# A change to a kernel

A Trainium2 kernel in raw Bass for eight cores. Each change is traced through the code before it is run; then its result is given, and at the end why.

## The inputs

The reference program's inputs, by name, type and shape, before any split over the cores:

~~~text
x: float32 [8, 1024, 128]
adj: int32 [1024, 1024]
L0_gnn_Wq: float32 [128, 128]
L0_gnn_bq: float32 [128]
L0_gnn_Wk: float32 [128, 128]
L0_gnn_bk: float32 [128]
L0_gnn_Wv: float32 [128, 128]
L0_gnn_bv: float32 [128]
L0_gnn_Wo: float32 [128, 128]
L0_gnn_bo: float32 [128]
L0_gnn_gamma: float32 [128]
L0_gnn_beta: float32 [128]
L1_gnn_W: float32 [128, 128]
L1_gnn_a: float32 [256, 1]
L2_gnn_wq: float32 [128, 128]
L2_gnn_bq: float32 [128]
L2_gnn_wk: float32 [128, 128]
L2_gnn_bk: float32 [128]
L2_gnn_wv: float32 [128, 128]
L2_gnn_bv: float32 [128]
L2_gnn_wo: float32 [128, 128]
L2_gnn_bo: float32 [128]
L3_gnn_W: float32 [8, 128, 16]
L3_gnn_a_src: float32 [8, 16]
L3_gnn_a_dst: float32 [8, 16]
L3_gnn_beta_tilde: float32 []
L3_gnn_W_out: float32 [128, 128]
~~~

## The kernel

This version passes the check below. Parts that the changes do not touch are left out, as marked.

~~~python
from contextlib import ExitStack
import numpy as np
import concourse.bass as bass
from concourse import mybir
F32 = mybir.dt.float32
F32R = mybir.dt.float32r
BF16 = mybir.dt.bfloat16
I32 = mybir.dt.int32
ACT = mybir.ActivationFunctionType
ALU = mybir.AluOpType
AX = mybir.AxisListType
P = 128
B, N, D = 8, 1024, 128
T = N // P
HALF = 512
NH = N // HALF
H0, DH0 = 4, 32
H3, DH3 = 8, 16
SLOT3 = 32
SCALE = 1.0 / float(np.sqrt(DH0))
E_HI, E_LO = float(np.exp(10.0)), float(np.exp(-10.0))
BIG = 1e38
FLOOR = -1e30
ALPHA = 0.2
PRIOR_EPS = 1e-6
LN_EPS = 1e-5
EXP_AND_LN = 6
RING = 6
UNITS0 = 2 * NH * T
CHUNKS0 = NH * T
CAPPED = range(7, 28, 4)
O0_AT = 24
PREPARE_AT = 3
MASK_AHEAD = 3
EDGES_AT = 4
EDGES_EARLY = 3
UNITS2 = T * H0
EARLY_HEADS = 1
WARM = 4
COPY_LAG, T_LAG, VALUES_LAG = 2, 1, 1
PT_RING = 8
CHUNKS3 = H3 * T // 4
REFILL = 3
SHARED = (3, 5, 9, 12)
G0_DONE = 13
FACTORS_SPREAD = (2, 3, 0, 1, 7, 4, 5, 6)
ROW_TILE = 32
FACTORS_KEPT = (3, 7, 2, 6)
def by_gpsimd(n):
    return (2, 3) if n in SHARED else (3,)
POOL_ORDER = [(n, k) for n in range(CHUNKS3) for k in by_gpsimd(n)]
VECTOR_ORDER = [(0, 2), (1, 2), (0, 0), (0, 1), (1, 0), (1, 1)]
# ... lines 53 to 57 left out
def tiles_until(order, n):
    return 1 + max(at for at, (m, _) in enumerate(order) if m <= n)
WQ, WK, WV, WO = 0, 1, 2, 3
WOUT3 = 8
MATRICES = ["L0_gnn_Wq", "L0_gnn_Wk", "L0_gnn_Wv", "L0_gnn_Wo", "L2_gnn_wq", "L2_gnn_wk", "L2_gnn_wv",
            "L2_gnn_wo", "L3_gnn_W_out"]
COLS = ["L0_gnn_bq", "L0_gnn_bk", "L2_gnn_bq", "L2_gnn_bk"]
ROWS = ["L0_gnn_bv", "L0_gnn_bo", "L0_gnn_gamma", "L0_gnn_beta", "L2_gnn_bv", "L2_gnn_bo",
        "L1_gnn_a", "L3_gnn_a_src", "L3_gnn_a_dst"]
SQUARE = len(MATRICES)
BV0, BO0, GAMMA, BETA, BV2, BO2, A1, _, A3_SRC, A3_DST = range(10)
SIGNALS = (
# ... lines 70 to 86 left out
    def __init__(self, eng, sem):
        self.eng, self.sem, self.n = eng, sem, 0
    def __call__(self, ins):
        self.n += 1
        ins.then_inc(self.sem, 1)
        self.eng.wait_ge(self.sem, self.n)
def blocks(ap):
    return ap.rearrange("p (t d) -> p t d", d=P)
def spread(ap, n):
    return ap.unsqueeze(2).broadcast_to((ap.shape[0], ap.shape[1], n))
def repeat(ap, n):
    return ap.unsqueeze(1).broadcast_to((ap.shape[0], n, ap.shape[1]))
def build(nc, a, out):
    with ExitStack() as ctx:
        def sb(name, shape, dt=F32):
            return ctx.enter_context(nc.sbuf_tensor(name, shape, dt))
        def sem(name):
            return ctx.enter_context(nc.semaphore(name))
# ... lines 105 to 115 left out
        ident = sb("ident", [P, P])
# ... lines 117 to 122 left out
        pick_q = sb("pick_q", [P, H0, 6, DH0], F32R)
        amax = sb("amax", [P, 8])
        xin = sb("xin", [P, N])
        xs = sb("xs", [P, N])
        hn = sb("hn", [P, N])
# ... lines 128 to 135 left out
        empty_row = mask_free[0:1, N:2 * N]
        scratch = pair[:, 1, :]
        cn3 = hn[:]
        v3 = sb("v3", [P, T, H3, SLOT3])
        bnst = sb("bnst", [P, T, 6])
        mv = sb("mv", [P, T, 2])
        veps, lnv, isd, nwt, rstd = (sb(n, [P, T]) for n in ("veps", "lnv", "isd", "nwt", "rstd"))
        dmax1 = sb("dmax1", [P, 2])
        small1 = sb("small1", [P, 4, T])
        small2 = sb("small2", [P, 3, UNITS2])
        dm1, c1, d1, rz1 = (small1[:, i, :] for i in range(4))
        v1 = pair[:].rearrange("p a (t c) -> p (a t) c", c=256)
        tiles1 = [ring[:, i, :] for i in range(RING)] + [xin[:], vn[:]]
# ... lines 149 to 158 left out
        with nc.sbuf_tensor("kq0", [P, 2, N], F32) as kq0:
            k0T, q0T = kq0[:, 0, :], kq0[:, 1, :]
        with (nc.sbuf_tensor("parts", [P, 4, N], F32R) as parts,
              nc.sbuf_tensor("stacks", [P, 2 * H0, N], F32R) as stacks):
# ... lines 163 to 167 left out
        psum = ctx.enter_context(nc.psum_tensor("psum", [P, 3, N], F32))
        acc = ctx.enter_context(nc.psum_tensor("acc", [P, NH, HALF], F32))
        def slot0(u):
            return (u if u < O0_AT else u + 1) % 3
        slot = [psum[:, i, :] for i in range(3)]
        def cap(u):
            return pair[:, 0, CAPPED.index(u) % 2 * HALF:(CAPPED.index(u) % 2 + 1) * HALF]
        def stack_at(i, h, of_q):
            return slot[(2 + 2 * h + of_q) % 3][:, i * HALF:(i + 1) * HALF]
        def stacked(i, h):
            return i * H0 + h + 1
        def tile3(n, k):
            if k in by_gpsimd(n):
                return pool_ring3[POOL_ORDER.index((n, k)) % len(pool_ring3)]
            return ring3[VECTOR_ORDER.index((n, k)) % len(ring3)]
# ... lines 183 to 189 left out
        S = {name: sem(name) for name in SIGNALS.split()}
# ... lines 191 to 194 left out
        def _(sp):
            for i in range(NH):
                cs = slice(i * HALF, (i + 1) * HALF)
                sp.dma_start(xin[:, cs], a["x"][:, cs]).then_inc(S[f"x_in{i}"], 16)
            sp.wait_ge(S["x_in1"], 16)
            for c in range(T):
                sp.dma_start(edge[:, c, :].bitcast(I32), a["adjT"][c * P:(c + 1) * P, :]).then_inc(adjT_in[c], 16)
            sp.dma_start(wT[:, 4:SQUARE, :], a["matrices"][:, 4:SQUARE, :]).then_inc(S["weights_in"], 16)
            sp.dma_start(w1[:, 0:P], a["L1_gnn_W"]).then_inc(S["weights_in"], 16)
            sp.dma_start(w3[:, 0:P], a["L3_gnn_W"]).then_inc(S["weights_in"], 16)
            sp.dma_start(beta3[:, 0:1], a["L3_gnn_beta_tilde"].broadcast_to((P, 1))).then_inc(S["weights_in"], 16)
            for c in range(T):
                if c >= 2:
                    sp.wait_ge(S["maskN_ready"], c - 1)
                sp.dma_start(adj_stage[:, c % 2, :].bitcast(I32),
                             a["adj"][c * P:(c + 1) * P, :]).then_inc(adj_in[c % 2], 16)
            for i in range(NH):
                cs = slice(i * HALF, (i + 1) * HALF)
                sp.wait_ge(S["x_done"], i + 1)
                sp.dma_start(out[:, cs], xs[:, cs]).then_inc(S["x_stored"], 16)
            sp.wait_ge(S["x_stored"], NH * 16)
        n_weights = 16 * 4
        @block.gpsimd
        def _(pool):
            pool.memset(ident[:], 0.0).then_inc(S["pool_link"], 1)
            pool.wait_ge(S["pool_link"], 1)
            pool.affine_select(out=ident[:], in_=ident[:], compare_op=ALU.not_equal, fill=1.0, base=0,
                               pattern=[[-1, P]], channel_multiplier=1).then_inc(S["pool_link"], 1)
            pool.memset(ones[:], 1.0)
            pool.memset(onesB[:], 1.0)
            pool.memset(pick_k[:].bitcast(F32), 0.0)
            pool.memset(pick_q[:].bitcast(F32), 0.0).then_inc(S["pool_link"], 1)
            pool.wait_ge(S["pool_link"], 3)
            pool.tensor_copy(identB[:], ident[:])
            for picked, at in ((pick_k, 1), (pick_k, 3), (pick_q, 2), (pick_q, 3)):
                last = pool.tensor_copy(picked[:, :, at, :], ident[:].rearrange("p (h f) -> p h f", h=H0))
            last.then_inc(S["consts"], 1)
            pool.wait_ge(S["hT_psum"], 2)
            pool.tensor_scalar(hn[:], hn[:], 0.0, None, ALU.max).then_inc(S["pool_link"], 1)
            pool.wait_ge(S["pool_link"], 4)
            pool.wait_ge(S["rows_in"], 16)
            pool.tensor_tensor(blocks(hn[:]), blocks(hn[:]), repeat(rows[:, BO0, :], T), ALU.add)
            pool.tensor_tensor(blocks(xin[:]), blocks(xin[:]), repeat(rows[:, BETA, :], T),
                               ALU.add).then_inc(S["biased"], 1)
            def upper_bound(u):
                half, c = u // 2 // T, u // 2 % T
                if half == 0:
                    pool.wait_ge(S["mask0_ready"], c + 1)
                if CAPPED.index(u) >= 2:
                    pool.wait_ge(S["p0_ready"], CAPPED[CAPPED.index(u) - 2] + 1)
                pool.tensor_scalar(cap(u), maskB[:, c, half * HALF:(half + 1) * HALF], E_HI, E_LO, ALU.add,
                                   ALU.max).then_inc(S["cap_ready"], 1)
            for m in range(CHUNKS0):
                for u in (2 * m + 4, 2 * m + 5):
                    if u in CAPPED:
                        upper_bound(u)
                if m % T and m < CHUNKS0 - 1:
                    half = slice(m // T * HALF, (m // T + 1) * HALF)
                    pool.wait_ge(S["ctx0_read"], m + 1)
                    if m % T > 1:
                        pool.wait_ge(S["ctx0_added"], m - m // T - 1)
                    pool.tensor_tensor(ctx0[:, half], ctx0[:, half], part0[:, m % 2, :],
                                       ALU.add).then_inc(S["ctx0_added"], 1)
            pool.wait_ge(S["s0_ready"], UNITS0)
            for c in range(T):
                if c == 1:
                    pool.wait_ge(S["h_ready"], 6)
                pool.wait_ge(adj_in[c % 2], 16 * (c // 2 + 1))
                pool.tensor_scalar(maskB[:, c, :], adj_stage[:, c % 2, :].bitcast(I32), 0.0, -BIG, ALU.is_equal,
                                   ALU.mult).then_inc(S["maskN_ready"], 1)
            pool.wait_ge(S["maskN_ready"], T)
            pool.memset(v3[:], 0.0).then_inc(S["v3_zero"], 1)
            pool.wait_ge(S["h_ready"], 6)
            pool.tensor_tensor(blocks(xs[:]), blocks(xs[:]), repeat(rows[:, BO2, :], T),
                               ALU.add).then_inc(S["biased"], 1)
            for c in range(T):
                pool.wait_ge(S["g_ready"], c + 1)
                pool.tensor_tensor(edge[:, c, :], edge[:, c, :], mask1[:, c, :], ALU.mult).then_inc(S["edge_ready"], 1)
            pool.wait_ge(S["edge_ready"], T)
            for n in range(CHUNKS3):
                for k in by_gpsimd(n):
                    tile = tile3(n, k)
                    pool.wait_ge(S["t3_ready"], POOL_ORDER.index((n, k)) + 1)
                    pool.tensor_tensor(tile, tile, edge[:, n % T, :], ALU.mult).then_inc(S["p3_pool"], 1)
        @block.tensor
        def _(pe):
            mm = nc.tensor.matmul
            def transpose_blocks(dst, src):
                for t in range(T):
                    last = nc.tensor.transpose(dst[:, t * P:(t + 1) * P], src[:, t * P:(t + 1) * P], ident[:])
                return last
            def transpose_half(dst, src, i):
                for t in range(i * T // 2, (i + 1) * T // 2):
                    last = nc.tensor.transpose(dst[:, t * P:(t + 1) * P], src[:, t * P:(t + 1) * P], ident[:])
                return last
            def keep_clock(dst, products):
                for _ in range(products):
                    mm(dst, ident[:], ident[:], start=True, stop=True)
            def h_transposed(layer, i, dst):
                pe.wait_ge(S["h_ready"], 2 * layer + i + 1)
                transpose_half(dst, hx, i).then_inc(S["hT_psum"], 1)
            def project_T(layer, dst, w, i):
                pe.wait_ge(S["hT_ready"], 2 * layer + i + 1)
                return mm(dst[:, i * HALF:(i + 1) * HALF], w, hT[:, i * HALF:(i + 1) * HALF],
                          start=True, stop=True)
            def project_rows(dst, lhs, w, i):
                for t in range(i * T // 2, (i + 1) * T // 2):
                    last = mm(dst[:, t * P:(t + 1) * P], lhs[:, t * P:(t + 1) * P], w, start=True, stop=True)
                return last
            def project_values(k):
                for i in range(2):
                    last = project_rows(acc[:].rearrange("p i c -> p (i c)"), hT, wT[:, 4 * k + WV, :], i)
                last.then_inc(S["v_psum"], 1)
# ... lines 308 to 321 left out
            def first_projections():
                values = acc[:].rearrange("p i c -> p (i c)")
                h_transposed(0, 0, slot[2])
                pe.wait_ge(S["weights0_in"], 2 * 16)
                for i in range(NH):
                    project_T(0, slot[0], wT[:, WK, :], i).then_inc(S["k_psum"], 1)
                    project_T(0, slot[1], wT[:, WQ, :], i).then_inc(S["q_psum"], 1)
                    if i == 0:
                        h_transposed(0, 1, slot[2])
                    last = project_rows(values, hT, wT[:, WV, :], i)
                last.then_inc(S["v_psum"], 1)
            def queries_keys():
                for i in range(NH):
                    h_transposed(2, i, slot[2])
                    if i == 1:
                        stack_heads(0, range(EARLY_HEADS, H0))
                    project_T(2, slot[0], wT[:, 4 + WK, :], i).then_inc(S["k_psum"], 1)
                    project_T(2, slot[1], wT[:, 4 + WQ, :], i).then_inc(S["q_psum"], 1)
                    if i == 0:
                        keep_clock(slot[2][:, HALF:HALF + P], WARM)
                        stack_heads(0, range(EARLY_HEADS))
                project_values(1)
                stack_heads(1)
            def layer0():
                def scores(n):
                    half, c = n // T, n % T
                    cols_q = slice(half * HALF, (half + 1) * HALF)
                    if 2 * n == O0_AT + 2:
                        pe.wait_ge(S["o0_read"], 1)
                    if n >= 1:
                        pe.wait_ge(S["e0_done"], 2 * n if 2 * n == O0_AT else 2 * n - 1)
                    dst = [slot[slot0(2 * n + h // 2)][:, h % 2 * HALF:(h % 2 + 1) * HALF] for h in range(H0)]
                    for h in range(H0):
                        hs = slice(h * DH0, (h + 1) * DH0)
                        last = mm(dst[h], k0T[hs, c * P:(c + 1) * P], q0T[hs, cols_q],
                                  start=True, stop=2 * n + h // 2 in CAPPED)
                    if half == 0:
                        pe.wait_ge(S["mask0_ready"], c + 1)
                    for u in (2 * n, 2 * n + 1):
                        if u in CAPPED:
                            continue
                        for i in range(2):
                            last = mm(dst[u % 2 * 2 + i], identB[:], maskB[:, c, cols_q], start=False, stop=True)
                        last.then_inc(S["s0_ready"], 2 if u + 1 in CAPPED else 1)
                def values(m):
                    c = m % T
                    pe.wait_ge(S["p0_ready"], 2 * m + 2)
                    if m == 0:
                        pe.wait_ge(S["v_ready"], 1)
                    for k, read, done in ((1, "z0_read", "z0_done"), (0, "ctx0_read", "pv0_done")):
                        if m >= 1:
                            pe.wait_ge(S[read], m)
                        for h in range(H0):
                            lhs = vn[:, c * P + h * DH0:c * P + (h + 1) * DH0] if k == 0 else ones[:, 0:DH0]
                            last = mm(acc[h * DH0:(h + 1) * DH0, k, :], lhs,
                                      ring[:, (2 * m + h // 2) % RING, (h % 2) * HALF:(h % 2 + 1) * HALF],
                                      start=True, stop=True)
                        last.then_inc(S[done], 1)
                pe.wait_ge(S["k0_ready"], NH)
                pe.wait_ge(S["q0_ready"], NH)
                for n in range(CHUNKS0):
                    scores(n)
                    if 2 * n + 2 == O0_AT:
                        pe.wait_ge(S["ctx0_added"], T - 1)
                        pe.wait_ge(S["ctx0_read"], T)
                        pe.wait_ge(S["e0_done"], O0_AT - 2)
                        project_rows(slot[O0_AT % 3], ctx0, wT[:, WO, :], 0).then_inc(S["o0_psum"], 1)
                    if n:
                        values(n - 1)
                values(CHUNKS0 - 1)
                pe.wait_ge(S["ctx0_read"], CHUNKS0)
                pe.wait_ge(S["ctx0_added"], CHUNKS0 - NH - 1)
                for t in range(T // 2, T):
                    bs, of_half = slice(t * P, (t + 1) * P), slice(t * P - HALF, (t + 1) * P - HALF)
                    mm(slot[0][:, bs], ctx0[:, bs], wT[:, WO, :], start=True, stop=False)
                    last = mm(slot[0][:, bs], part0[:, (CHUNKS0 - 1) % 2, of_half], wT[:, WO, :],
                              start=False, stop=True)
                last.then_inc(S["o0_psum"], 1)
# ... lines 400 to 430 left out
                def scores(w):
                    blk, h = w // H0, w % H0
                    if w >= 2:
                        pe.wait_ge(S["nm2_ready"], w - 1)
                    for i in range(NH):
                        cs = slice(i * HALF, (i + 1) * HALF)
                        last = mm(slot[1 - w % 2][:, cs], qs[:, h, blk * P:(blk + 1) * P], ks[:, h, cs],
                                  start=True, stop=True)
                    last.then_inc(S["s2_ready"], 1)
                def transposed(w):
                    pe.wait_ge(S["p2_ready"], w + 1)
                    for i, copied in enumerate(("t2_even", "t2_odd")):
                        if w:
                            pe.wait_ge(S[copied], w)
                        transpose_half(slot[2], ring[:, w % RING, :], i).then_inc(S["t2_psum"], 1)
# ... lines 446 to 471 left out
                def degrees(i):
                    for c in range(T):
                        last = mm(slot[2][0:1, i * HALF:(i + 1) * HALF], onesB[:],
                                  mask1[:, c, i * HALF:(i + 1) * HALF], start=(c == 0), stop=(c == T - 1))
                    last.then_inc(S["degree_psum"], 1)
# ... lines 477 to 507 left out
                def row_factor(h, dst, i, group):
                    rs, cs = slice(group * ROW_TILE, (group + 1) * ROW_TILE), slice(i * HALF, (i + 1) * HALF)
                    at = group * ROW_TILE + h
                    return mm(dst[i], ident[rs, at:at + 1].broadcast_to((ROW_TILE, P)), tB[rs, cs],
                              start=True, stop=True)
                def row_factors(heads, dsts):
                    for at, (h, dst) in enumerate(zip(heads, dsts)):
                        for i in range(NH):
                            last = row_factor(h, dst, i, (2 * at + i) % 4)
                        last.then_inc(S["r3_psum"], 1)
# ... lines 518 to 574 left out
        def _(act):
            link = Links(act, S["act_link"])
            go = nc.scalar.activation
            act.dma_start(wT[:, 0:4, :], a["matrices"][:, 0:4, :]).then_inc(S["weights0_in"], 16)
            with nc.allow_non_contiguous_dma("a few columns, once"):
                act.dma_start(cols[:], a["columns"]).then_inc(S["weights0_in"], 16)
            act.add_instruction(mybir.InstLoadActFuncSet(act_func_set_id=EXP_AND_LN,
                                                         name=nc.get_next_instruction_name(),
                                                         engine=mybir.EngineType.Activation))
            isds = [0]
            def inverse_deviation(i):
                ts = slice(i * T // 2, (i + 1) * T // 2)
                isds[0] += 1
                act.wait_ge(S["var_ready"], isds[0])
                link(go(lnv[:, ts], veps[:, ts], ACT.Ln))
                go(isd[:, ts], lnv[:, ts], ACT.Exp, scale=-0.5).then_inc(S["isd_ready"], 1)
            def h_transposed(layer, halves=range(2), at=0):
                for i in halves:
                    act.wait_ge(S["hT_psum"], 2 * layer + i + 1)
                    cs = slice(i * HALF, (i + 1) * HALF)
                    src = acc[:, i, :] if layer == 1 else slot[at][:, cs]
                    go(hT[:, cs], src, ACT.Relu, accum_out=hsum[:, i:i + 1]).then_inc(S["hT_ready"], 1)
            def keys0(i):
                cs = slice(i * HALF, (i + 1) * HALF)
                act.wait_ge(S["k_psum"], i + 1)
                go(k0T[:, cs], slot[0][:, cs], ACT.Identity, bias=cols[:, 1:2]).then_inc(S["k0_ready"], 1)
            def upper_parts(i):
                cs = slice(i * HALF, (i + 1) * HALF)
                act.wait_ge(S["k_psum"], NH + i + 1)
                go(k_parts[:, 0, cs], slot[0][:, cs], ACT.Identity, bias=cols[:, 3:4]).then_inc(S["k_hi"], 1)
                act.wait_ge(S["q_psum"], NH + i + 1)
                go(q_parts[:, 0, cs], slot[1][:, cs], ACT.Identity, bias=cols[:, 2:3]).then_inc(S["q_hi"], 1)
            def stacked_keys(i, heads=range(H0)):
                cs = slice(i * HALF, (i + 1) * HALF)
                for h in heads:
                    act.wait_ge(S["stack_psum"], 2 * stacked(i, h) - 1)
                    go(ks[:, h, cs], stack_at(i, h, 0), ACT.Copy).then_inc(S["k_stacked"], 1)
            def softplus():
                act.wait_ge(S["beta_e"], 1)
                link(go(beta3[:, 1:2], beta3[:, 1:2], ACT.Exp, scale=-1.0))
                go(beta3[:, 1:2], beta3[:, 1:2], ACT.Ln, bias=1.0).then_inc(S["beta_ready"], 1)
            def layer0():
                def weights(u):
                    act.wait_ge(S["s0_ready"], u + 1)
                    if u >= RING:
                        act.wait_ge(S["pv0_done"], (u - RING) // 2 + 1)
                    go(ring[:, u % RING, :], slot[slot0(u)], ACT.Exp, scale=SCALE).then_inc(S["e0_done"], 1)
                def inverse_sums(m):
                    act.wait_ge(S["z0_done"], m + 1)
                    if m >= 2:
                        act.wait_ge(S["ctx0_read"], m - 1)
                    go(rzs[:, m % 2, :], acc[:, 1, :], ACT.Ln).then_inc(S["z0_read"], 1)
                    act.wait_ge(S["z0_read"], m + 1)
                    go(rzs[:, m % 2, :], rzs[:, m % 2, :], ACT.Exp, scale=-1.0).then_inc(S["rz0_ready"], 1)
                def edge_mask(c):
                    act.wait_ge(S["edge_relu"], c + 1)
                    go(mask1[:, c, :], edge[:, c, :], ACT.Sign).then_inc(S["mask1_ready"], 1)
                for n in range(CHUNKS0):
                    if n >= 2:
                        inverse_sums(n - 2)
                    weights(2 * n)
                    if EDGES_AT < n <= EDGES_AT + T:
                        edge_mask(n - EDGES_AT - 1)
                    if n == PREPARE_AT + 1:
                        softplus()
                    if n == O0_AT // 2 + 2:
                        inverse_deviation(0)
                    weights(2 * n + 1)
                inverse_sums(CHUNKS0 - 2)
                inverse_deviation(0)
                inverse_sums(CHUNKS0 - 1)
            def edge_powers(chunks):
                for c in chunks:
                    act.wait_ge(S["mask1_ready"], c + 1)
                    link(go(edge[:, c, :], edge[:, c, :], ACT.Ln, scale=amax[:, 3:4], bias=amax[:, 4:5]))
                    go(edge[:, c, :], edge[:, c, :], ACT.Exp, scale=beta3[:, 2:3]).then_inc(S["g_ready"], 1)
            def layer1():
                edge_powers(range(1, EDGES_EARLY))
                act.wait_ge(S["s1_shifted"], 1)
                go(tB[:, 0:HALF], tA[:, 0:HALF], ACT.Exp, scale=-(1 - ALPHA)).then_inc(S["r1_ready"], 1)
                act.wait_ge(S["dm1_ready"], 1)
                go(c1, dm1, ACT.Exp, scale=1 - ALPHA)
                go(d1, dm1, ACT.Exp, scale=ALPHA).then_inc(S["c1_ready"], 1)
                act.wait_ge(S["s1_shifted"], 2)
                go(tB[:, HALF:N], tA[:, HALF:N], ACT.Exp, scale=-(1 - ALPHA)).then_inc(S["r1_ready"], 1)
                edge_powers(range(EDGES_EARLY, T))
                def negative(i):
                    cs = slice(i * HALF, (i + 1) * HALF)
                    act.wait_ge(S["neg1_ready"], i + 1)
                    go(tC[:, cs], tC[:, cs], ACT.Exp).then_inc(S["e1_ready"], 1)
                negative(0)
                inverse_deviation(0)
                h_transposed(2, [0], at=2)
                negative(1)
                upper_parts(0)
                inverse_deviation(1)
                stacked_keys(0, range(EARLY_HEADS))
                h_transposed(2, [1], at=2)
                stacked_keys(0, range(EARLY_HEADS, H0))
                upper_parts(1)
            def layer2():
                def weights(w):
                    act.wait_ge(S["nm2_ready"], w + 1)
                    go(ring[:, w % RING, :], ring[:, w % RING, :], ACT.Exp, scale=-1.0,
                       bias=nm2[:, w:w + 1], accum_out=z2[:, w:w + 1]).then_inc(S["p2_ready"], 1)
                def copy_odd(w):
                    act.wait_ge(S["t2_psum"], 2 * w + 2)
                    if w >= PT_RING:
                        act.wait_ge(S["pv2_done"], (w - PT_RING) // H0 + 1)
                    go(pT[w % PT_RING][:, HALF:N], slot[2][:, HALF:N], ACT.Copy).then_inc(S["t2_odd"], 1)
# ... lines 685 to 688 left out
                for w in range(UNITS2 - COPY_LAG, UNITS2):
                    copy_odd(w)
                for i in range(2):
                    cs = slice(i * HALF, (i + 1) * HALF)
                    act.wait_ge(S["rzT2_psum"], i + 1)
                    go(tC[:, cs], slot[0][:, cs], ACT.Copy).then_inc(S["rzT2_ready"], 1)
                for i in range(2):
                    inverse_deviation(i)
                act.wait_ge(S["nm2_ready"], UNITS2)
                for i in range(2):
                    cs = slice(i * HALF, (i + 1) * HALF)
                    act.wait_ge(S["degree_psum"], i + 1)
                    go(empty_row[:, cs], slot[2][0:1, cs], ACT.Relu, scale=-1.0,
                       bias=1.0).then_inc(S["empty_ready"], 1)
            def layer3():
                for i in range(2):
                    cs = slice(i * HALF, (i + 1) * HALF)
                    act.wait_ge(S["s3_shifted"], i + 1)
                    go(tB[:, cs], tA[:, cs], ACT.Exp, scale=-(1 - ALPHA)).then_inc(S["r3_ready"], 1)
                act.wait_ge(S["dm3_ready"], 1)
                go(c3, dm3, ACT.Exp, scale=1 - ALPHA)
                go(d3, dm3, ACT.Exp, scale=ALPHA).then_inc(S["c3_ready"], 1)
                def keep_factors(h, src):
                    act.wait_ge(S["r3_psum"], FACTORS_SPREAD.index(h) + 1)
                    go(fac3[h], src, ACT.Copy).then_inc(S["fac3_ready"], 1)
# ... lines 714 to 742 left out
                    act.wait_ge(S["cT3_psum"], i + 1)
                    go(tA[:, cs], slot[2][:, cs], ACT.Copy).then_inc(S["cT3_ready"], 1)
            act.wait_ge(S["x_in1"], 16)
            act.dma_start(rows[:].rearrange("p r c -> p (r c)"),
                          a["rows"].broadcast_to((P, (A3_DST + 1) * P))).then_inc(S["rows_in"], 16)
            for i in range(NH):
                inverse_deviation(i)
                h_transposed(0, [i], at=2)
                if i == 0:
                    act.wait_ge(S["weights0_in"], 2 * 16)
            for i in range(NH):
                keys0(i)
            layer0()
            h_transposed(1, [0])
            inverse_deviation(1)
            inverse_deviation(1)
            act.wait_ge(S["beta_e"], 2)
            act.wait_ge(S["adjf"], 1)
            edge_powers(range(1))
            h_transposed(1, [1])
            layer1()
            stacked_keys(1)
            layer2()
            h_transposed(3)
            layer3()
        @block.vector
        def _(v):
            link = Links(v, S["dve_link"])
            isds = [0]
            def half_blocks(i):
                return range(T) if i is None else range(i * T // 2, (i + 1) * T // 2)
            def block_stats(i, src):
                for t in half_blocks(i):
                    last = v.bn_stats(bnst[:, t, :], src[:, t * P:(t + 1) * P])
                link(last)
            def norm_stats(i, src):
                block_stats(i, src)
                half_stats(i)
            def half_stats(i):
                ts = half_blocks(i)
                for t in ts:
                    last = v.bn_aggr(mv[:, t, :], bnst[:, t, :])
                link(last)
                cs = slice(ts[0], ts[-1] + 1)
                v.tensor_scalar(veps[:, cs], mv[:, cs, 1], LN_EPS, None, ALU.add).then_inc(S["var_ready"], 1)
            def inverse_std(i):
                ts = half_blocks(i)
                cs = slice(ts[0], ts[-1] + 1)
                isds[0] += 1
                v.wait_ge(S["isd_ready"], isds[0])
                link(v.tensor_tensor(nwt[:, cs], isd[:, cs], isd[:, cs], ALU.mult))
                link(v.scalar_tensor_tensor(out=nwt[:, cs], in0=nwt[:, cs], scalar=-0.5, in1=veps[:, cs],
                                            op0=ALU.mult, op1=ALU.mult))
                link(v.scalar_tensor_tensor(out=rstd[:, cs], in0=nwt[:, cs], scalar=1.5, in1=isd[:, cs],
                                            op0=ALU.add, op1=ALU.mult))
            def norm_apply(i, dst, src):
                inverse_std(i)
                for t in half_blocks(i):
                    bs = slice(t * P, (t + 1) * P)
                    last = v.tensor_scalar(dst[:, bs], src[:, bs], mv[:, t, 0:1], rstd[:, t:t + 1],
                                           ALU.subtract, ALU.mult)
                return last
            def values(k):
                v.wait_ge(S["v_psum"], k + 1)
                if k == 0:
                    v.wait_ge(S["rows_in"], 16)
                v.tensor_tensor(blocks(vn[:]), blocks(acc[:].rearrange("p i c -> p (i c)")),
                                repeat(rows[:, (BV0, BV2)[k], :], T), ALU.add).then_inc(S["v_ready"], 1)
            def layer0_mask(c):
                v.wait_ge(adjT_in[c], 16)
                v.tensor_scalar(maskB[:, c, :], edge[:, c, :].bitcast(I32), 0.0, -BIG, ALU.is_equal,
                                ALU.mult).then_inc(S["mask0_ready"], 1)
            def queries0(i):
                cs = slice(i * HALF, (i + 1) * HALF)
                v.wait_ge(S["weights0_in"], 2 * 16)
                v.wait_ge(S["q_psum"], i + 1)
                v.tensor_scalar(q0T[:, cs], slot[1][:, cs], cols[:, 0:1], None, ALU.add).then_inc(S["q0_ready"], 1)
            def lower_parts(i):
                cs = slice(i * HALF, (i + 1) * HALF)
                for parts, src, col, hi, done in ((k_parts, slot[0], 3, "k_hi", "k_split"),
                                                  (q_parts, slot[1], 2, "q_hi", "q_split")):
                    v.wait_ge(S[hi], i + 1)
                    v.scalar_tensor_tensor(out=parts[:, 1, cs], in0=src[:, cs], scalar=cols[:, col:col + 1],
                                           in1=parts[:, 0, cs].bitcast(F32), op0=ALU.add,
                                           op1=ALU.subtract).then_inc(S[done], 1)
            def stacked_queries(i, heads=range(H0)):
                cs = slice(i * HALF, (i + 1) * HALF)
                for h in heads:
                    v.wait_ge(S["stack_psum"], 2 * stacked(i, h))
                    v.tensor_copy(qs[:, h, cs], stack_at(i, h, 1)).then_inc(S["q_stacked"], 1)
            def edges_as_floats(c):
                v.tensor_scalar(edge[:, c, :], edge[:, c, :].bitcast(I32), 0.0, 0.0, ALU.max, ALU.max,
                                accum_out=largest[:, c:c + 1]).then_inc(S["edge_relu"], 1)
# ... lines 836 to 849 left out
            def softplus_start():
                link(v.tensor_scalar(beta3[:, 1:2], beta3[:, 0:1], -1.0, None, ALU.mult))
                v.tensor_scalar(beta3[:, 3:4], beta3[:, 0:1], 0.0, None, ALU.max)
                link(v.tensor_tensor(beta3[:, 1:2], beta3[:, 1:2], beta3[:, 0:1], ALU.max))
                v.sem_inc(S["beta_e"], 1)
            def softplus_end():
                v.wait_ge(S["beta_ready"], 1)
                v.tensor_tensor(beta3[:, 2:3], beta3[:, 1:2], beta3[:, 3:4], ALU.add).then_inc(S["beta_e"], 1)
            def layer0():
                def clip(u):
                    v.wait_ge(S["e0_done"], u + 1)
                    tile = ring[:, u % RING, :]
                    if u in CAPPED:
                        heads = tile.rearrange("p (h q) -> p h q", h=2)
                        v.wait_ge(S["cap_ready"], CAPPED.index(u) + 1)
                        v.scalar_tensor_tensor(out=heads, in0=heads, scalar=E_LO, in1=repeat(cap(u), 2),
                                               op0=ALU.max, op1=ALU.min).then_inc(S["p0_ready"], 1)
                    else:
                        v.tensor_scalar(tile, tile, E_LO, E_HI, ALU.max, ALU.min).then_inc(S["p0_ready"], 1)
                def scale(m):
                    v.wait_ge(S["rz0_ready"], m + 1)
                    v.wait_ge(S["pv0_done"], m + 1)
                    half = slice(m // T * HALF, (m // T + 1) * HALF)
                    if m % T and m >= 2 and (m - 2) % T:
                        v.wait_ge(S["ctx0_added"], (m - 2) - (m - 2) // T)
                    dst = part0[:, m % 2, :] if m % T else ctx0[:, half]
                    v.tensor_tensor(dst, acc[:, 0, :], rzs[:, m % 2, :], ALU.mult).then_inc(S["ctx0_read"], 1)
                def residual(i):
                    cs = slice(i * HALF, (i + 1) * HALF)
                    v.wait_ge(S["biased"], 1)
                    v.wait_ge(S["o0_psum"], i + 1)
                    link(v.tensor_tensor(tA[:, cs], slot[O0_AT % 3 if i == 0 else 0][:, cs], hn[:, cs], ALU.add))
                    v.sem_inc(S["o0_read"], 1)
                def centre(i):
                    for t in half_blocks(i):
                        bs = slice(t * P, (t + 1) * P)
                        last = v.scalar_tensor_tensor(out=tA[:, bs], in0=tA[:, bs], scalar=mv[:, t, 0:1],
                                                      in1=rows[:, GAMMA, :], op0=ALU.subtract, op1=ALU.mult)
                    link(last)
                def scale_and_add(i):
                    inverse_std(i)
                    for t in half_blocks(i):
                        bs = slice(t * P, (t + 1) * P)
                        last = v.scalar_tensor_tensor(out=xs[:, bs], in0=tA[:, bs], scalar=rstd[:, t:t + 1],
                                                      in1=xin[:, bs], op0=ALU.mult, op1=ALU.add)
                    link(last)
                for n in range(CHUNKS0):
# ... lines 897 to 922 left out
                    if n == EDGES_AT + T:
                        v.wait_ge(S["edge_relu"], T)
                        v.tensor_reduce(amax[:, 0:1], largest[:], AX.X, ALU.max).then_inc(S["amax_t"], 1)
                scale(CHUNKS0 - 2)
                scale(CHUNKS0 - 1)
                norm_apply(0, hx, xs).then_inc(S["h_ready"], 1)
                residual(1)
                v.wait_ge(S["amax_tr"], 1)
                v.tensor_reduce(amax[0:1, 1:2], slot[0][0:1, 0:P], AX.X, ALU.max).then_inc(S["amax_row"], 1)
                norm_stats(1, tA)
                centre(1)
# ... lines 934 to 937 left out
                link(v.reciprocal(amax[:, 3:4], amax[:, 2:3]))
                v.tensor_scalar(amax[:, 4:5], amax[:, 3:4], PRIOR_EPS, None, ALU.mult).then_inc(S["adjf"], 1)
                v.wait_ge(S["d1_psum"], 1)
                v.tensor_reduce(dmax1[:, 0:1], slot[1][:, 0:HALF], AX.X, ALU.max)
                norm_apply(1, hx, xs).then_inc(S["h_ready"], 1)
            def layer1():
                v.wait_ge(S["d1_psum"], 2)
# ... lines 945 to 947 left out
                for i in range(2):
                    cs = slice(i * HALF, (i + 1) * HALF)
                    v.wait_ge(S["s1_psum"], i + 1)
                    v.tensor_scalar(tA[:, cs], slot[2][:, cs], dmax1[:, 0:1], -100.0, ALU.add,
                                    ALU.max).then_inc(S["s1_shifted"], 1)
                v.wait_ge(S["v1_psum"], 1)
                view = psum[:, 0:2, :].rearrange("p s (k c) -> p (s k) c", c=256)
                v.tensor_scalar(dm1, view[:, :, P], dmax1[:, 0:1], None, ALU.subtract).then_inc(S["dm1_ready"], 1)
                v.wait_ge(S["c1_ready"], 1)
                v.tensor_copy(v1[:, :, P], d1)
                v.tensor_tensor(v1[:, :, 0:P], view[:, :, 0:P], spread(d1, P), ALU.mult)
                v.wait_ge(S["r1_ready"], 2)
                for c in range(T):
                    v.wait_ge(S["mask1_ready"], c + 1)
                    v.scalar_tensor_tensor(out=tiles1[c], in0=tB[:], scalar=c1[:, c:c + 1],
                                           in1=mask1[:, c, :], op0=ALU.max, op1=ALU.mult).then_inc(S["p1_ready"], 1)
                for i in range(2):
                    cs, ts = slice(i * HALF, (i + 1) * HALF), slice(i * T // 2, (i + 1) * T // 2)
# ... lines 966 to 978 left out
            def layer2():
                def row_max(w):
                    v.wait_ge(S["s2_ready"], w + 1)
                    v.wait_ge(S["maskN_ready"], w // H0 + 1)
                    if w >= RING:
                        v.wait_ge(S["t2_psum"], 2 * (w - RING + 1))
                    v.tensor_tensor_reduce(out=ring[:, w % RING, :], in0=slot[1 - w % 2], in1=maskB[:, w // H0, :],
                                           scale=-SCALE, scalar=-FLOOR, op0=ALU.add, op1=ALU.min,
                                           accum_out=nm2[:, w:w + 1]).then_inc(S["nm2_ready"], 1)
                def copy_even(w):
                    v.wait_ge(S["t2_psum"], 2 * w + 1)
                    if w >= PT_RING:
                        v.wait_ge(S["pv2_done"], (w - PT_RING) // H0 + 1)
                    v.tensor_copy(pT[w % PT_RING][:, 0:HALF], slot[2][:, 0:HALF]).then_inc(S["t2_even"], 1)
# ... lines 993 to 1014 left out
                for i in range(2):
                    norm_apply(i, hx, xs).then_inc(S["h_ready"], 1)
            def layer3():
                for i in range(2):
# ... lines 1019 to 1022 left out
                v.tensor_scalar(diag3[:], ident[:, 0:H3], dmax3[:, 0:1], None,
                                ALU.mult).then_inc(S["dmax3_ready"], 1)
                v.wait_ge(S["s3_psum"], 1)
                for i in range(2):
                    cs = slice(i * HALF, (i + 1) * HALF)
                    v.tensor_scalar(tA[:, cs], slot[2][:, cs], dmax3[:, 0:1], -100.0, ALU.add,
                                    ALU.max).then_inc(S["s3_shifted"], 1)
                v.wait_ge(S["v3_psum"], 1)
                view = psum[:, 0:2, :].rearrange("p s (k c) -> p (s k) c", c=256)
# ... lines 1032 to 1039 left out
                v.wait_ge(S["c3_ready"], 1)
                v.tensor_scalar(nc3, c3, -1.0, None, ALU.mult).then_inc(S["nc3_ready"], 1)
                v.wait_ge(S["v3_zero"], 1)
                v.tensor_copy(v3[:, :, :, DH3], d3)
                d3w = spread(d3.rearrange("p t h -> p (t h)"), DH3).rearrange("p (t h) f -> p t h f", h=H3)
                v.tensor_tensor(v3[:, :, :, 0:DH3], view[:, :, 0:P].rearrange("p t (h f) -> p t h f", h=H3), d3w,
                                ALU.mult).then_inc(S["v3_ready"], 1)
                def normalise(g, i):
                    ts = half_blocks(i)
                    ws = slice(4 * ts[0], 4 * ts[-1] + 4)
                    nat = sums3_nat[g].rearrange("p (w c) -> p w c", c=SLOT3)
                    link(v.reciprocal(rz3[:, g, ws], nat[:, ws, DH3]))
                    dst = blocks(cn3)[:, ts[0]:ts[-1] + 1, g * 64:g * 64 + 64]
                    return v.tensor_tensor(dst.rearrange("p t (h f) -> p t h f", h=4),
                                           nat[:, ws, 0:DH3].rearrange("p (t h) f -> p t h f", h=4),
                                           spread(rz3[:, g, ws], DH3).rearrange("p (t h) f -> p t h f", h=4), ALU.mult)
                for at, (n, k) in enumerate(VECTOR_ORDER):
# ... lines 1057 to 1066 left out
                    v.scalar_tensor_tensor(out=tile3(n, k), in0=slot[k], scalar=c3[:, c, h:h + 1],
                                           in1=edge[:, c, :], op0=ALU.max, op1=ALU.mult).then_inc(S["p3_ready"], 1)
                    if (n, k) == (CHUNKS3 - 1, 1):
                        v.wait_ge(S["on3_psum"], 1)
# ... lines 1071 to 1075 left out
                for i in range(2):
                    cs = slice(i * HALF, (i + 1) * HALF)
                    v.wait_ge(S["o3_psum"], i + 1)
                    v.tensor_tensor(xs[:, cs], xs[:, cs], slot[0][:, cs], ALU.add).then_inc(S["x_done"], 1)
            v.wait_ge(S["x_in0"], 16)
            norm_stats(0, xin)
            v.wait_ge(S["x_in1"], 16)
            block_stats(1, xin)
            norm_apply(0, hx, xin).then_inc(S["h_ready"], 1)
            half_stats(1)
            norm_apply(1, hx, xin).then_inc(S["h_ready"], 1)
            queries0(0)
            layer0_mask(0)
            queries0(1)
            values(0)
            layer0()
# ... lines 1092 to 1112 left out
def kernel(**inputs):
# ... lines 1114 to 1117 left out
    aps = {name: nc.dram_tensor(f"in_{name}", value.shape, mybir.dt.from_np(value.dtype), kind="ExternalInput").ap()
           for name, value in per_core[0].items()}
    out = nc.dram_tensor("out_0", (P, N), F32, kind="ExternalOutput").ap()
# ... lines 1121 to 1126 left out
~~~

## The check

Each version is built for the chip and then run in the instruction-level simulator with its race detector on. The run must end, and the outputs must be finite and agree with the reference within bounds. A version can fail by a data race, a semaphore race, a deadlock, NaN or inf, wrong values, a read of memory that it has not written, or a refusal by the build. The simulator fills memory that was never written with NaN and refuses most reads of bytes that still belong to an earlier tile.

## Change 1, to the kernel above

~~~diff
--- before.py
+++ after.py
@@ -139,7 +139,7 @@
         v3 = sb("v3", [P, T, H3, SLOT3])
         bnst = sb("bnst", [P, T, 6])
         mv = sb("mv", [P, T, 2])
-        veps, lnv, isd, nwt, rstd = (sb(n, [P, T]) for n in ("veps", "lnv", "isd", "nwt", "rstd"))
+        rstd, minus_half = (sb(n, [P, T]) for n in ("rstd", "minus_half"))
         dmax1 = sb("dmax1", [P, 2])
         small1 = sb("small1", [P, 4, T])
         small2 = sb("small2", [P, 3, UNITS2])
@@ -216,19 +216,29 @@
         n_weights = 16 * 4
         @block.gpsimd
         def _(pool):
-            pool.memset(ident[:], 0.0).then_inc(S["pool_link"], 1)
-            pool.wait_ge(S["pool_link"], 1)
-            pool.affine_select(out=ident[:], in_=ident[:], compare_op=ALU.not_equal, fill=1.0, base=0,
-                               pattern=[[-1, P]], channel_multiplier=1).then_inc(S["pool_link"], 1)
+            link = Links(pool, S["pool_link"])
+            isds = [0]
+            def inverse_deviation(i):
+                ts = slice(i * T // 2, (i + 1) * T // 2)
+                isds[0] += 1
+                pool.wait_ge(S["var_ready"], isds[0])
+                link(pool.tensor_scalar(rstd[:, ts], mv[:, ts, 1], LN_EPS, None, ALU.add))
+                pool.tensor_tensor(rstd[:, ts], rstd[:, ts], minus_half[:, ts],
+                                   ALU.pow).then_inc(S["isd_ready"], 1)
+            link(pool.memset(ident[:], 0.0))
+            link(pool.affine_select(out=ident[:], in_=ident[:], compare_op=ALU.not_equal, fill=1.0, base=0,
+                                    pattern=[[-1, P]], channel_multiplier=1))
+            pool.memset(minus_half[:], -0.5)
             pool.memset(ones[:], 1.0)
             pool.memset(onesB[:], 1.0)
             pool.memset(pick_k[:].bitcast(F32), 0.0)
-            pool.memset(pick_q[:].bitcast(F32), 0.0).then_inc(S["pool_link"], 1)
-            pool.wait_ge(S["pool_link"], 3)
+            link(pool.memset(pick_q[:].bitcast(F32), 0.0))
             pool.tensor_copy(identB[:], ident[:])
             for picked, at in ((pick_k, 1), (pick_k, 3), (pick_q, 2), (pick_q, 3)):
                 last = pool.tensor_copy(picked[:, :, at, :], ident[:].rearrange("p (h f) -> p h f", h=H0))
             last.then_inc(S["consts"], 1)
+            for i in range(2):
+                inverse_deviation(i)
             pool.wait_ge(S["hT_psum"], 2)
             pool.tensor_scalar(hn[:], hn[:], 0.0, None, ALU.max).then_inc(S["pool_link"], 1)
             pool.wait_ge(S["pool_link"], 4)
@@ -248,6 +258,8 @@
                 for u in (2 * m + 4, 2 * m + 5):
                     if u in CAPPED:
                         upper_bound(u)
+                if m in (O0_AT // 2 - 1, CHUNKS0 - 2):
+                    inverse_deviation(0)
                 if m % T and m < CHUNKS0 - 1:
                     half = slice(m // T * HALF, (m // T + 1) * HALF)
                     pool.wait_ge(S["ctx0_read"], m + 1)
@@ -255,18 +267,24 @@
                         pool.wait_ge(S["ctx0_added"], m - m // T - 1)
                     pool.tensor_tensor(ctx0[:, half], ctx0[:, half], part0[:, m % 2, :],
                                        ALU.add).then_inc(S["ctx0_added"], 1)
+            for i in range(2):
+                inverse_deviation(1)
             pool.wait_ge(S["s0_ready"], UNITS0)
+            pool.wait_ge(S["h_ready"], 4)
             for c in range(T):
                 if c == 1:
+                    for i in range(2):
+                        inverse_deviation(i)
                     pool.wait_ge(S["h_ready"], 6)
                 pool.wait_ge(adj_in[c % 2], 16 * (c // 2 + 1))
                 pool.tensor_scalar(maskB[:, c, :], adj_stage[:, c % 2, :].bitcast(I32), 0.0, -BIG, ALU.is_equal,
                                    ALU.mult).then_inc(S["maskN_ready"], 1)
             pool.wait_ge(S["maskN_ready"], T)
             pool.memset(v3[:], 0.0).then_inc(S["v3_zero"], 1)
-            pool.wait_ge(S["h_ready"], 6)
             pool.tensor_tensor(blocks(xs[:]), blocks(xs[:]), repeat(rows[:, BO2, :], T),
                                ALU.add).then_inc(S["biased"], 1)
+            for i in range(2):
+                inverse_deviation(i)
             for c in range(T):
                 pool.wait_ge(S["g_ready"], c + 1)
                 pool.tensor_tensor(edge[:, c, :], edge[:, c, :], mask1[:, c, :], ALU.mult).then_inc(S["edge_ready"], 1)
@@ -581,13 +599,6 @@
             act.add_instruction(mybir.InstLoadActFuncSet(act_func_set_id=EXP_AND_LN,
                                                          name=nc.get_next_instruction_name(),
                                                          engine=mybir.EngineType.Activation))
-            isds = [0]
-            def inverse_deviation(i):
-                ts = slice(i * T // 2, (i + 1) * T // 2)
-                isds[0] += 1
-                act.wait_ge(S["var_ready"], isds[0])
-                link(go(lnv[:, ts], veps[:, ts], ACT.Ln))
-                go(isd[:, ts], lnv[:, ts], ACT.Exp, scale=-0.5).then_inc(S["isd_ready"], 1)
             def h_transposed(layer, halves=range(2), at=0):
                 for i in halves:
                     act.wait_ge(S["hT_psum"], 2 * layer + i + 1)
@@ -637,11 +648,8 @@
                         edge_mask(n - EDGES_AT - 1)
                     if n == PREPARE_AT + 1:
                         softplus()
-                    if n == O0_AT // 2 + 2:
-                        inverse_deviation(0)
                     weights(2 * n + 1)
                 inverse_sums(CHUNKS0 - 2)
-                inverse_deviation(0)
                 inverse_sums(CHUNKS0 - 1)
             def edge_powers(chunks):
                 for c in chunks:
@@ -663,11 +671,9 @@
                     act.wait_ge(S["neg1_ready"], i + 1)
                     go(tC[:, cs], tC[:, cs], ACT.Exp).then_inc(S["e1_ready"], 1)
                 negative(0)
-                inverse_deviation(0)
                 h_transposed(2, [0], at=2)
                 negative(1)
                 upper_parts(0)
-                inverse_deviation(1)
                 stacked_keys(0, range(EARLY_HEADS))
                 h_transposed(2, [1], at=2)
                 stacked_keys(0, range(EARLY_HEADS, H0))
@@ -692,8 +698,6 @@
                     cs = slice(i * HALF, (i + 1) * HALF)
                     act.wait_ge(S["rzT2_psum"], i + 1)
                     go(tC[:, cs], slot[0][:, cs], ACT.Copy).then_inc(S["rzT2_ready"], 1)
-                for i in range(2):
-                    inverse_deviation(i)
                 act.wait_ge(S["nm2_ready"], UNITS2)
                 for i in range(2):
                     cs = slice(i * HALF, (i + 1) * HALF)
@@ -746,7 +750,6 @@
             act.dma_start(rows[:].rearrange("p r c -> p (r c)"),
                           a["rows"].broadcast_to((P, (A3_DST + 1) * P))).then_inc(S["rows_in"], 16)
             for i in range(NH):
-                inverse_deviation(i)
                 h_transposed(0, [i], at=2)
                 if i == 0:
                     act.wait_ge(S["weights0_in"], 2 * 16)
@@ -754,8 +757,6 @@
                 keys0(i)
             layer0()
             h_transposed(1, [0])
-            inverse_deviation(1)
-            inverse_deviation(1)
             act.wait_ge(S["beta_e"], 2)
             act.wait_ge(S["adjf"], 1)
             edge_powers(range(1))
@@ -779,24 +780,14 @@
                 block_stats(i, src)
                 half_stats(i)
             def half_stats(i):
-                ts = half_blocks(i)
-                for t in ts:
+                for t in half_blocks(i):
                     last = v.bn_aggr(mv[:, t, :], bnst[:, t, :])
-                link(last)
-                cs = slice(ts[0], ts[-1] + 1)
-                v.tensor_scalar(veps[:, cs], mv[:, cs, 1], LN_EPS, None, ALU.add).then_inc(S["var_ready"], 1)
-            def inverse_std(i):
-                ts = half_blocks(i)
-                cs = slice(ts[0], ts[-1] + 1)
+                last.then_inc(S["var_ready"], 1)
+            def wait_for_rstd():
                 isds[0] += 1
                 v.wait_ge(S["isd_ready"], isds[0])
-                link(v.tensor_tensor(nwt[:, cs], isd[:, cs], isd[:, cs], ALU.mult))
-                link(v.scalar_tensor_tensor(out=nwt[:, cs], in0=nwt[:, cs], scalar=-0.5, in1=veps[:, cs],
-                                            op0=ALU.mult, op1=ALU.mult))
-                link(v.scalar_tensor_tensor(out=rstd[:, cs], in0=nwt[:, cs], scalar=1.5, in1=isd[:, cs],
-                                            op0=ALU.add, op1=ALU.mult))
             def norm_apply(i, dst, src):
-                inverse_std(i)
+                wait_for_rstd()
                 for t in half_blocks(i):
                     bs = slice(t * P, (t + 1) * P)
                     last = v.tensor_scalar(dst[:, bs], src[:, bs], mv[:, t, 0:1], rstd[:, t:t + 1],
@@ -887,7 +878,7 @@
                                                       in1=rows[:, GAMMA, :], op0=ALU.subtract, op1=ALU.mult)
                     link(last)
                 def scale_and_add(i):
-                    inverse_std(i)
+                    wait_for_rstd()
                     for t in half_blocks(i):
                         bs = slice(t * P, (t + 1) * P)
                         last = v.scalar_tensor_tensor(out=xs[:, bs], in0=tA[:, bs], scalar=rstd[:, t:t + 1],
@@ -1080,9 +1071,8 @@
             v.wait_ge(S["x_in0"], 16)
             norm_stats(0, xin)
             v.wait_ge(S["x_in1"], 16)
-            block_stats(1, xin)
+            norm_stats(1, xin)
             norm_apply(0, hx, xin).then_inc(S["h_ready"], 1)
-            half_stats(1)
             norm_apply(1, hx, xin).then_inc(S["h_ready"], 1)
             queries0(0)
             layer0_mask(0)
~~~

### Trace

1. The diff, hunk by hunk.
 - Declarations: `veps, lnv, isd, nwt` go, and `minus_half` [128, 8] comes beside `rstd`.
 - GpSimd prologue: `Links(pool, S["pool_link"])` replaces three hand-written pool_link steps. `inverse_deviation` (mv, rstd, minus_half, var_ready, isd_ready) is added and called for halves 0 and 1 before the hn block.
 - GpSimd layer 0 loop: a call at m = 11 and at m = 14, then two calls for half 1.
 - GpSimd mask loop: a wait for h_ready 4, and calls (0), (1) at c == 1. The later h_ready 6 wait goes, and calls (0), (1) follow the xs bias.
 - ScalarE: `inverse_deviation` and its ten calls go.
 - VectorE: `half_stats` signals from bn_aggr, and `inverse_std` becomes `wait_for_rstd`. The prologue does both halves' statistics before the first apply.

2. Space and operands. Five [128, 8] fp32 tensors become two, so SBUF use falls. Every operand of the new instructions is in SBUF, so GpSimd can reach it. The shapes agree: `mv[:, ts, 1]`, `rstd[:, ts]` and `minus_half[:, ts]` are all [128, 4]. `ALU.pow` with two tensors on GpSimd is a new form, and the Trainium skill does not say whether it is accepted. That leaves a small doubt about the build.

3. Is `minus_half` written before it is read? `pool.memset(minus_half[:], -0.5)` comes before `link(pool.memset(pick_q...))`, three memsets later. The link waits only on the pick_q memset. On each Q7 core the queue is FIFO, and completion of pick_q needs all eight cores, so each has passed the minus_half memset. The wait covers it.

4. mv and rstd between engines. VectorE's last bn_aggr of a half raises var_ready, and GpSimd waits for the count before reading `mv[:, ts, 1]`. VectorE reads rstd only after `v.wait_ge(S["isd_ready"], isds[0])`. Can a later GpSimd write to rstd overtake VectorE's reads of the old value? The next var_ready for that half comes from a bn_aggr queued behind those applies on VectorE's FIFO, so no.
 In the prologue, norm_stats(0) gives var 1 and norm_stats(1) gives var 2. Apply 0 waits for isd 1 and apply 1 for isd 2. The GpSimd calls (0), (1) match.

5. Count pool_link by hand, since helper and literals now share it.
 - `link(memset ident)`: n = 1, value 1, wait 1.
 - `link(affine_select)`: n = 2, value 2, wait 2.
 - `link(memset pick_q)`: n = 3, value 3, wait 3.
 - inverse_deviation(0), `link(pool.tensor_scalar(rstd...))`: n = 4, value 4, wait 4.
 - inverse_deviation(1): n = 5, value 5, wait 5.
 The next lines are unchanged: `pool.tensor_scalar(hn[:], hn[:], 0.0, None, ALU.max).then_inc(S["pool_link"], 1)` and `pool.wait_ge(S["pool_link"], 4)`. In the old code the value was 3 here, so 4 meant that hn had finished. Now it is 5 before the hn instruction is issued, and the wait for 4 passes at once.

6. Does anything else order the hn write before its next use? The following lines are `pool.wait_ge(S["rows_in"], 16)` and `pool.tensor_tensor(blocks(hn[:]), blocks(hn[:]), repeat(rows[:, BO0, :], T), ALU.add)`. rows_in comes from the ScalarE DMA of the rows and says nothing about hn. So the add reads and rewrites all [128, 1024] of hn with no completion wait on the clamp that writes them.
 Could queue order close this? The Trainium skill on GPSIMD says that completion gates only what waits on the semaphore and that consecutive Pool instructions are no barrier between the Q7 cores. Its stale-read hazard concerns partitions written by a different core. Here each core reads its own 16 partitions, so the chip may well give the right numbers. The check includes a race detector, however, and the kernel places an explicit completion wait at exactly this dependency. That wait is now empty, leaving a write followed by an unordered read and write of the same bytes.

7. The shift carries on. The clamp raises pool_link to 6, but `Links.n` stays 5. At m = 11, inverse_deviation(0) calls link: n = 6, its tensor_scalar raises the value to 7, and `wait_ge(pool_link, 6)` can be met by the clamp's increment alone. `pool.tensor_tensor(rstd[:, ts], rstd[:, ts], minus_half[:, ts], ALU.pow)` then reads rstd without a wait on the `mv + LN_EPS` write. At m = 14, n = 7 while the value before its instruction is already 7, so the same happens. The last call has n = 13 with 13 already reached. All eight later uses are one behind, each an unordered read after write on rstd. The increments all come from one engine's queue, so the lost completion ordering, rather than two engines competing for a wait, is the primary effect.

8. Could a deadlock come first? At m = 11 GpSimd serves cap(27), since 2m + 5 = 27, then waits for var_ready 3 before its own ctx0 add. The value of ctx0_added is then 7 + 2 = 9 (m = 1..7, 9, 10). scale(13) needs 11 - 1 = 10, which is the add of m = 11. If the half 0 statistics came after scale(13) on VectorE, there would be a cycle; scale(12) needs only 9. VectorE's layer 0 loop is left out there, so this stays open. At m = 14 the value is 12, and scale(15) needs 13 - 1 = 12, so it is satisfied.
 In any case the hn pair of step 6 runs long before m = 11. Reaching it needs var_ready 1 and 2 and hT_psum 2. Both VectorE statistics precede any wait on isd_ready, so GpSimd is fed and arrives there.

9. Later waits. `wait_ge(h_ready, 4)` needs isd 3 to 6, and the calls at m = 11, at m = 14 and after the loop supply them first. At c == 1, calls 7 and 8 precede h_ready 6, which needs them. The deleted h_ready 6 wait before the xs bias is still covered by the one at c == 1 on the same queue. Calls 9 and 10 come after all maskN_ready increments and the second biased increment, so the printed VectorE waits of layer 2 have what they need. ScalarE loses only its waits on var_ready, with the blocks that used them. No cycle shows in the printed lines.

10. Weighing. The certain fault is the stale literal 4 after two extra link increments: the hn clamp and the hn bias add are unordered on every schedule. The rstd pairs from m = 11 on repeat it. The deadlock of step 8 is only possible and later, and a build refusal of pow has no line behind it. Wrong values are unlikely to come first, since each core keeps to its own partitions. The forecast is that the race detector stops the run at the access to hn, as a data race.

Verdict before the run: it fails with a data race (chance of passing: 5 in 100).

### Result

The version failed with a data race.

~~~text
RaceCondition: Single-core race (core 0)
READ(hn) without proper synchronization with prior op WRITE(hn) which is Pool instruction #22, but this READ is only synchronized with Pool instructions through #21.
Prior Instruction I-114 :  PL TensorScalarPtr wait:S[hT_psum]>=2 out=[dt.float32@hn_set:[[1024, 128], [1, 1024]]] in=[dt.float32@hn_set:[[1024, 128], [1, 1024]], 0] op0=AluOpType.max reverse0=False op1=AluOpType.bypass reverse1=False apply_transpose=False is_tensor_scalar_addr=False is_scalar_tensor_tensor=False is_tensor_tensor_scan=False negate_second_output=False  update:S[pool_link]++1
Current Instruction I-117 :  PL TensorTensor wait:S[rows_in]>=16 out=[dt.float32@hn_set:[[1024, 128], [1, 1024]]] in=[dt.float32@hn_set:[[1024, 128], [1, 1024]], dt.float32@rows_set+128:[[1280, 128], [0, 8], [1, 128]]] op=AluOpType.add 
~~~

## Trying a fix

Steps 5 to 7 found it: I-114, the clamp of hn, is Pool instruction #22, and I-117 follows the empty wait for 4. The clamp must use `link`. Likewise, `half_stats` lost its VectorE wait, so `centre(1)` reads `mv` unordered after `bn_aggr`; `Links` on var_ready restores it.

~~~diff
--- before.py
+++ after.py
@@ -241,6 +241,5 @@
                 inverse_deviation(i)
             pool.wait_ge(S["hT_psum"], 2)
-            pool.tensor_scalar(hn[:], hn[:], 0.0, None, ALU.max).then_inc(S["pool_link"], 1)
-            pool.wait_ge(S["pool_link"], 4)
+            link(pool.tensor_scalar(hn[:], hn[:], 0.0, None, ALU.max))
             pool.wait_ge(S["rows_in"], 16)
             pool.tensor_tensor(blocks(hn[:]), blocks(hn[:]), repeat(rows[:, BO0, :], T), ALU.add)
@@ -780,8 +779,9 @@
                 block_stats(i, src)
                 half_stats(i)
+            stats_done = Links(v, S["var_ready"])
             def half_stats(i):
                 for t in half_blocks(i):
                     last = v.bn_aggr(mv[:, t, :], bnst[:, t, :])
-                last.then_inc(S["var_ready"], 1)
+                stats_done(last)
             def wait_for_rstd():
                 isds[0] += 1
~~~

The clamp now takes count 6 and is waited for, so the eight later links on GpSimd also wait for their own increments. VectorE waits for each `bn_aggr` on var_ready, whose counts it alone appears to raise, so no cycle arises there. The remaining risks are the left-out VectorE loop, where the call at m = 11 could close a cycle, and a left-out read that relied on the links of the removed `inverse_std`. Both look less likely than a pass. Chance of passing: 84 in 100.

The patched version passed the check.

The pass confirms the counts on pool_link and that the added waits on var_ready close no cycle; it was not run on a chip. Linking the clamp cures the reported fault. No run tested the `half_stats` hunk alone. It gives VectorE back the completion wait that `link(last)` made, which is more order than needed where `wait_for_rstd` comes next, since isd_ready already follows var_ready. The forecast's risk at m = 11 rested on left-out lines.

## Why change 1 failed

The rule is that on GpSimd or VectorE a read of what an earlier instruction of the same engine wrote also needs a wait or an explicit drain that covers the producer's completion. Completion gates only what waits on the semaphore, as step 6 says. Before the change three increments preceded the clamp, so the literal 4 was that wait. The `mv` read in `centre` falls under the same rule, and `link(last)` protected it.

On a chip the harm is unclear. Both instructions start at partition 0, so each Q7 core reads only what it wrote. The Trainium skill's measured stale read concerns a different core. Not run.

The trace in hindsight. The forecast was right. Steps 5 and 6 decided it, and they hold. One count is loose: in step 3 the `pick_q` memset is the fourth after that of `minus_half`, with three between, and nothing rests on it.

Step 7's second fault recounts correctly (n = 13 against 13 already reached at the last call), but no run shows it; the patched version lacks it, since the clamp is now linked. Step 8's possible cycle rested on left-out lines; the pass, which keeps those calls, settles it for the simulator, along with step 2's doubt about `ALU.pow`.

One omission: `half_stats` lost `link(last)`, so in `norm_stats(1, tA)` followed by `centre(1)`, VectorE reads `mv[:, t, 0:1]` with no wait on its own `bn_aggr`. Step 4 checked the order of `mv` only for GpSimd's read. The patched version waits on var_ready in `half_stats` through `stats_done(last)`; no run shows the fault by itself.

To carry over. When a change puts a counting helper on a semaphore that the same engine also increments or waits on with literal values, recount every remaining literal. When a helper's linked wait is removed, look for same-engine readers that relied on it.
